# Moving the layer-0 FFN gating front end (transposes, logits, exponent) ahead of the layer-1 LoRA weight folds, with a new PSUM bank assignment

A Trainium2 kernel in raw Bass, reviewed for correctness before it was run.

## The reference

~~~python
import numpy as np
import jax
import jax.numpy as jnp
def _softmax(x, axis=-1):
    return jax.nn.softmax(x, axis=axis)
def _gelu(x):
    return jax.nn.gelu(x, approximate=True)
def _silu(x):
    return jax.nn.silu(x)
def _sigmoid(x):
    return jax.nn.sigmoid(x)
def _layernorm(x, axis=-1, eps=1e-05):
    m = jnp.mean(x, axis=axis, keepdims=True)
    v = jnp.var(x, axis=axis, keepdims=True)
    return (x - m) / jnp.sqrt(v + eps)
def _scatter_add(tgt, idx, src, axis=0):
    return tgt.at[idx].add(src)
def _segment_sum(src, seg, n):
    return jax.ops.segment_sum(src, seg, n)
kernel_name = 'mk_xattn_ffn_d2_seqx_r8_2e4a65'
def setup_inputs(seed: int=0):
    np.random.seed(seed)
    _w = jnp.asarray
    def _rec_inputs():
        import jax
        import jax.numpy as jnp
        _rk = jax.random.key(seed)
        x = -0.000125 + 0.9999 * jax.random.normal(jax.random.fold_in(_rk, 1), (16, 128, 128), jnp.float32)
        _lenS = 128 - jax.random.randint(jax.random.fold_in(_rk, 7), (16,), 0, max(1, 128 // 4) + 1, jnp.int32)
        _lenS2 = 128 - jax.random.randint(jax.random.fold_in(_rk, 8), (16,), 0, max(1, 128 // 4) + 1, jnp.int32)
        _ctx_768P = jax.random.normal(jax.random.fold_in(_rk, 11), (16, 16, 96), jnp.float32)
        _ctx_768c = jax.random.dirichlet(jax.random.fold_in(_rk, 511), 0.3 * jnp.ones((16,), jnp.float32), (16, 128))
        _ctx_768t = jnp.einsum('bsk,bkd->bsd', _ctx_768c, _ctx_768P)
        _ctx_768t = _ctx_768t * jax.lax.rsqrt(jnp.mean(jnp.square(_ctx_768t)) + 1e-12) * 0.953939
        ctx_768 = 0.00272024 + 0.999456 * (_ctx_768t + 0.3 * jax.random.normal(jax.random.fold_in(_rk, 611), (16, 128, 96), jnp.float32))
        return (x, ctx_768)
    x, ctx_768 = _rec_inputs()
    def _L0_xattn_setup():
        import jax, jax.numpy as jnp
        import numpy as np
        N_HEADS = 16
        DIM_EMBED = 128
        DIM_CROSS = 96
        DIM_HEAD = DIM_EMBED // N_HEADS
        key = jax.random.key(seed)
        ks = jax.random.split(key, 10)
        B, Sq, Sk = (8, 512, 77)
        s_e = 1.0 / np.sqrt(DIM_EMBED)
        s_c = 1.0 / np.sqrt(DIM_CROSS)
        return {'x': jax.random.normal(ks[0], (B, Sq, DIM_EMBED), jnp.float32), 'y': jax.random.normal(ks[1], (B, Sk, DIM_CROSS), jnp.float32), 'wq': jax.random.normal(ks[2], (DIM_EMBED, DIM_EMBED), jnp.float32) * s_e, 'bq': jax.random.normal(ks[3], (DIM_EMBED,), jnp.float32) * 0.01, 'wk': jax.random.normal(ks[4], (DIM_CROSS, DIM_EMBED), jnp.float32) * s_c, 'bk': jax.random.normal(ks[5], (DIM_EMBED,), jnp.float32) * 0.01, 'wv': jax.random.normal(ks[6], (DIM_CROSS, DIM_EMBED), jnp.float32) * s_c, 'bv': jax.random.normal(ks[7], (DIM_EMBED,), jnp.float32) * 0.01, 'wo': jax.random.normal(ks[8], (DIM_EMBED, DIM_EMBED), jnp.float32) * s_e, 'bo': jax.random.normal(ks[9], (DIM_EMBED,), jnp.float32) * 0.01}
    _L0_xattn_all = _L0_xattn_setup()
    _L0_xattn_in = {k: v for k, v in _L0_xattn_all.items() if k in ('wq', 'bq', 'wk', 'bk', 'wv', 'bv', 'wo', 'bo')}
    del _L0_xattn_all
    def _L0_ffn_setup():
        import jax, jax.numpy as jnp
        import numpy as np
        key = jax.random.key(seed)
        k1, k2, k3 = jax.random.split(key, 3)
        B, T, D, E = (4, 256, 128, 8)
        x = jax.random.normal(k1, (B, T, D), dtype=jnp.float32)
        gate_w = jax.random.normal(k2, (E, D), dtype=jnp.float32) * (1.0 / np.sqrt(D))
        bound = float(np.sqrt(6.0 / (D + D)))
        We = jax.random.uniform(k3, (E, D, D), dtype=jnp.float32, minval=-bound, maxval=bound)
        return {'x': x, 'gate_w': gate_w, 'We': We}
    _L0_ffn_all = _L0_ffn_setup()
    _L0_ffn_in = {k: v for k, v in _L0_ffn_all.items() if k in ('gate_w', 'We')}
    del _L0_ffn_all
    def _L1_xattn_setup():
        import jax, jax.numpy as jnp
        import numpy as np
        HEADS = 16
        DIM_HEAD = 64
        RANK = 32
        LORA_W = 1.0
        IPA_SCALE = 1.0
        IPA_TOKENS = 4
        SCALE = DIM_HEAD ** (-0.5)
        def _split_heads(t):
            b, n, _ = t.shape
            return t.reshape(b, n, HEADS, DIM_HEAD).transpose(0, 2, 1, 3)
        def _merge_heads(t):
            b, h, n, d = t.shape
            return t.transpose(0, 2, 1, 3).reshape(b, n, h * d)
        def _attention(q_in, k_in, v_in):
            q = _split_heads(q_in)
            k = _split_heads(k_in)
            v = _split_heads(v_in)
            s = jnp.einsum('bhid,bhjd->bhij', q, k) * SCALE
            p = jax.nn.softmax(s, axis=-1)
            o = jnp.einsum('bhij,bhjd->bhid', p, v)
            return _merge_heads(o)
        def _lora(t, down, up, alpha):
            return t @ down @ up * (LORA_W * alpha[0] / RANK)
        key = jax.random.key(seed)
        ks = jax.random.split(key, 20)
        B, N, QD, CD, ID = (8, 512, 128, 96, HEADS * DIM_HEAD)
        CTX = 77 + IPA_TOKENS
        s = 0.02
        return {'x': jax.random.normal(ks[0], (B, N, QD), jnp.float32), 'context': jax.random.normal(ks[1], (B, CTX, CD), jnp.float32), 'Wq': jax.random.normal(ks[2], (QD, ID), jnp.float32) * s, 'Wk': jax.random.normal(ks[3], (CD, ID), jnp.float32) * s, 'Wv': jax.random.normal(ks[4], (CD, ID), jnp.float32) * s, 'Wo': jax.random.normal(ks[5], (ID, QD), jnp.float32) * s, 'bo': jnp.zeros((QD,), jnp.float32), 'q_down': jax.random.normal(ks[6], (QD, RANK), jnp.float32) * s, 'q_up': jax.random.normal(ks[7], (RANK, ID), jnp.float32) * s, 'q_alpha': jnp.ones((1,), jnp.float32) * RANK, 'k_down': jax.random.normal(ks[8], (CD, RANK), jnp.float32) * s, 'k_up': jax.random.normal(ks[9], (RANK, ID), jnp.float32) * s, 'k_alpha': jnp.ones((1,), jnp.float32) * RANK, 'v_down': jax.random.normal(ks[10], (CD, RANK), jnp.float32) * s, 'v_up': jax.random.normal(ks[11], (RANK, ID), jnp.float32) * s, 'v_alpha': jnp.ones((1,), jnp.float32) * RANK, 'o_down': jax.random.normal(ks[12], (ID, RANK), jnp.float32) * s, 'o_up': jax.random.normal(ks[13], (RANK, QD), jnp.float32) * s, 'o_alpha': jnp.ones((1,), jnp.float32) * RANK, 'Wk_ipa': jax.random.normal(ks[14], (CD, ID), jnp.float32) * s, 'Wv_ipa': jax.random.normal(ks[15], (CD, ID), jnp.float32) * s}
    _L1_xattn_all = _L1_xattn_setup()
    _L1_xattn_in = {k: v for k, v in _L1_xattn_all.items() if k in ('Wq', 'Wk', 'Wv', 'Wo', 'bo', 'q_down', 'q_up', 'q_alpha', 'k_down', 'k_up', 'k_alpha', 'v_down', 'v_up', 'v_alpha', 'o_down', 'o_up', 'o_alpha', 'Wk_ipa', 'Wv_ipa')}
    del _L1_xattn_all
    def _L1_ffn_setup():
        import jax, jax.numpy as jnp
        import numpy as np
        import math
        B, S, D = (4, 256, 128)
        E, DFF = (16, 256)
        CAP_FACTOR = 2.0
        ROUTER_HIDDEN = 128
        CAPACITY = int(math.ceil(S * CAP_FACTOR / E))
        key = jax.random.key(seed)
        ks = jax.random.split(key, 6)
        def uinit(k, shape, fan_in):
            bound = math.sqrt(3.0) * math.sqrt(1.0 / 3.0) / math.sqrt(fan_in)
            return jax.random.uniform(k, shape, jnp.float32, -bound, bound)
        return {'hidden_states': jax.random.normal(ks[0], (B, S, D), jnp.float32), 'router_w1': jax.random.normal(ks[1], (D, ROUTER_HIDDEN), jnp.float32) / math.sqrt(D), 'router_w2': jax.random.normal(ks[2], (ROUTER_HIDDEN, E), jnp.float32) / math.sqrt(ROUTER_HIDDEN), 'w1': uinit(ks[3], (E, D, DFF), D), 'w2': uinit(ks[4], (E, D, DFF), D), 'w3': uinit(ks[5], (E, DFF, D), DFF)}
    _L1_ffn_all = _L1_ffn_setup()
    _L1_ffn_in = {k: v for k, v in _L1_ffn_all.items() if k in ('router_w1', 'router_w2', 'w1', 'w2', 'w3')}
    del _L1_ffn_all
    return {'x': x, 'ctx_768': ctx_768, 'L0_xattn_wq': _L0_xattn_in['wq'], 'L0_xattn_bq': _L0_xattn_in['bq'], 'L0_xattn_wk': _L0_xattn_in['wk'], 'L0_xattn_bk': _L0_xattn_in['bk'], 'L0_xattn_wv': _L0_xattn_in['wv'], 'L0_xattn_bv': _L0_xattn_in['bv'], 'L0_xattn_wo': _L0_xattn_in['wo'], 'L0_xattn_bo': _L0_xattn_in['bo'], 'L0_ffn_gate_w': _L0_ffn_in['gate_w'], 'L0_ffn_We': _L0_ffn_in['We'], 'L1_xattn_Wq': _L1_xattn_in['Wq'], 'L1_xattn_Wk': _L1_xattn_in['Wk'], 'L1_xattn_Wv': _L1_xattn_in['Wv'], 'L1_xattn_Wo': _L1_xattn_in['Wo'], 'L1_xattn_bo': _L1_xattn_in['bo'], 'L1_xattn_q_down': _L1_xattn_in['q_down'], 'L1_xattn_q_up': _L1_xattn_in['q_up'], 'L1_xattn_q_alpha': _L1_xattn_in['q_alpha'], 'L1_xattn_k_down': _L1_xattn_in['k_down'], 'L1_xattn_k_up': _L1_xattn_in['k_up'], 'L1_xattn_k_alpha': _L1_xattn_in['k_alpha'], 'L1_xattn_v_down': _L1_xattn_in['v_down'], 'L1_xattn_v_up': _L1_xattn_in['v_up'], 'L1_xattn_v_alpha': _L1_xattn_in['v_alpha'], 'L1_xattn_o_down': _L1_xattn_in['o_down'], 'L1_xattn_o_up': _L1_xattn_in['o_up'], 'L1_xattn_o_alpha': _L1_xattn_in['o_alpha'], 'L1_xattn_Wk_ipa': _L1_xattn_in['Wk_ipa'], 'L1_xattn_Wv_ipa': _L1_xattn_in['Wv_ipa'], 'L1_ffn_router_w1': _L1_ffn_in['router_w1'], 'L1_ffn_router_w2': _L1_ffn_in['router_w2'], 'L1_ffn_w1': _L1_ffn_in['w1'], 'L1_ffn_w2': _L1_ffn_in['w2'], 'L1_ffn_w3': _L1_ffn_in['w3']}
def reference(x, ctx_768, L0_xattn_wq, L0_xattn_bq, L0_xattn_wk, L0_xattn_bk, L0_xattn_wv, L0_xattn_bv, L0_xattn_wo, L0_xattn_bo, L0_ffn_gate_w, L0_ffn_We, L1_xattn_Wq, L1_xattn_Wk, L1_xattn_Wv, L1_xattn_Wo, L1_xattn_bo, L1_xattn_q_down, L1_xattn_q_up, L1_xattn_q_alpha, L1_xattn_k_down, L1_xattn_k_up, L1_xattn_k_alpha, L1_xattn_v_down, L1_xattn_v_up, L1_xattn_v_alpha, L1_xattn_o_down, L1_xattn_o_up, L1_xattn_o_alpha, L1_xattn_Wk_ipa, L1_xattn_Wv_ipa, L1_ffn_router_w1, L1_ffn_router_w2, L1_ffn_w1, L1_ffn_w2, L1_ffn_w3):
    import jax
    import jax.numpy as jnp
    def _L0_xattn_ref(x, y, wq, bq, wk, bk, wv, bv, wo, bo):
        import jax, jax.numpy as jnp
        import numpy as np
        N_HEADS = 16
        DIM_EMBED = 128
        DIM_CROSS = 96
        DIM_HEAD = DIM_EMBED // N_HEADS
        B, Sq, E = x.shape
        H, D = (N_HEADS, DIM_HEAD)
        q = (x @ wq + bq).reshape(B, Sq, H, D).transpose(0, 2, 1, 3)
        k = (y @ wk + bk).reshape(B, -1, H, D).transpose(0, 2, 1, 3)
        v = (y @ wv + bv).reshape(B, -1, H, D).transpose(0, 2, 1, 3)
        scores = jnp.einsum('bhqd,bhkd->bhqk', q, k) / jnp.sqrt(jnp.asarray(D, x.dtype))
        attn = jax.nn.softmax(scores, axis=-1)
        out = jnp.einsum('bhqk,bhkd->bhqd', attn, v)
        out = out.transpose(0, 2, 1, 3).reshape(B, Sq, E)
        return out @ wo + bo
    def _L0_ffn_ref(x, gate_w, We):
        import jax, jax.numpy as jnp
        import numpy as np
        top_k = 2
        logits = jnp.einsum('btd,ed->bte', x, gate_w)
        top_val, top_idx = jax.lax.top_k(logits, top_k)
        top_w = jax.nn.softmax(top_val, axis=-1)
        y_all = jnp.einsum('btd,edm->btem', x, We)
        x_experts = jnp.take_along_axis(y_all, top_idx[..., None], axis=2)
        out = jnp.sum(x_experts * top_w[..., None], axis=2)
        return out
    def _L1_xattn_ref(x, context, Wq, Wk, Wv, Wo, bo, q_down, q_up, q_alpha, k_down, k_up, k_alpha, v_down, v_up, v_alpha, o_down, o_up, o_alpha, Wk_ipa, Wv_ipa):
        import jax, jax.numpy as jnp
        import numpy as np
        HEADS = 16
        DIM_HEAD = 64
        RANK = 32
        LORA_W = 1.0
        IPA_SCALE = 1.0
        IPA_TOKENS = 4
        SCALE = DIM_HEAD ** (-0.5)
        def _split_heads(t):
            b, n, _ = t.shape
            return t.reshape(b, n, HEADS, DIM_HEAD).transpose(0, 2, 1, 3)
        def _merge_heads(t):
            b, h, n, d = t.shape
            return t.transpose(0, 2, 1, 3).reshape(b, n, h * d)
        def _attention(q_in, k_in, v_in):
            q = _split_heads(q_in)
            k = _split_heads(k_in)
            v = _split_heads(v_in)
            s = jnp.einsum('bhid,bhjd->bhij', q, k) * SCALE
            p = jax.nn.softmax(s, axis=-1)
            o = jnp.einsum('bhij,bhjd->bhid', p, v)
            return _merge_heads(o)
        def _lora(t, down, up, alpha):
            return t @ down @ up * (LORA_W * alpha[0] / RANK)
        q_in = x @ Wq + _lora(x, q_down, q_up, q_alpha)
        end = context.shape[1] - IPA_TOKENS
        org_ctx = context[:, :end, :]
        ipa_ctx = context[:, end:, :]
        k_in = org_ctx @ Wk + _lora(org_ctx, k_down, k_up, k_alpha)
        v_in = org_ctx @ Wv + _lora(org_ctx, v_down, v_up, v_alpha)
        out = _attention(q_in, k_in, v_in)
        ipa_k = ipa_ctx @ Wk_ipa
        ipa_v = ipa_ctx @ Wv_ipa
        out_ipa = _attention(q_in, ipa_k, ipa_v)
        out = out + IPA_SCALE * out_ipa
        return out @ Wo + bo + _lora(out, o_down, o_up, o_alpha)
    def _L1_ffn_ref(hidden_states, router_w1, router_w2, w1, w2, w3):
        import jax, jax.numpy as jnp
        import numpy as np
        import math
        B, S, D = (4, 256, 128)
        E, DFF = (16, 256)
        CAP_FACTOR = 2.0
        ROUTER_HIDDEN = 128
        CAPACITY = int(math.ceil(S * CAP_FACTOR / E))
        b, s, d = hidden_states.shape
        e = w1.shape[0]
        cap = CAPACITY
        router_logits = jax.nn.silu(hidden_states @ router_w1) @ router_w2
        expert_probs = jax.nn.softmax(router_logits.transpose(0, 2, 1), axis=-1)
        expert_weights, token_indices = jax.lax.top_k(expert_probs, cap)
        expert_weights = expert_weights / (expert_weights.sum(-1, keepdims=True) + 1e-09)
        expert_inputs = jax.vmap(lambda h, i: h[i])(hidden_states, token_indices)
        gate = jax.nn.silu(jnp.einsum('becd,edf->becf', expert_inputs, w1))
        value = jnp.einsum('becd,edf->becf', expert_inputs, w2)
        expert_out = jnp.einsum('becf,efd->becd', gate * value, w3)
        weighted = expert_out * expert_weights[..., None]
        def combine(idx, vals):
            return jnp.zeros((s, d), vals.dtype).at[idx.reshape(-1)].add(vals.reshape(-1, d))
        output = jax.vmap(combine)(token_indices, weighted)
        return output
    x = x + _L0_xattn_ref(_layernorm(x, axis=-1), ctx_768, L0_xattn_wq, L0_xattn_bq, L0_xattn_wk, L0_xattn_bk, L0_xattn_wv, L0_xattn_bv, L0_xattn_wo, L0_xattn_bo)
    x = x + _L0_ffn_ref(_layernorm(x, axis=-1), L0_ffn_gate_w, L0_ffn_We)
    x = x + _L1_xattn_ref(_layernorm(x, axis=-1), ctx_768, L1_xattn_Wq, L1_xattn_Wk, L1_xattn_Wv, L1_xattn_Wo, L1_xattn_bo, L1_xattn_q_down, L1_xattn_q_up, L1_xattn_q_alpha, L1_xattn_k_down, L1_xattn_k_up, L1_xattn_k_alpha, L1_xattn_v_down, L1_xattn_v_up, L1_xattn_v_alpha, L1_xattn_o_down, L1_xattn_o_up, L1_xattn_o_alpha, L1_xattn_Wk_ipa, L1_xattn_Wv_ipa)
    x = x + _L1_ffn_ref(_layernorm(x, axis=-1), L1_ffn_router_w1, L1_ffn_router_w2, L1_ffn_w1, L1_ffn_w2, L1_ffn_w3)
    return x
_drawn_inputs = setup_inputs
def setup_inputs(seed=0):
    import zlib
    import numpy as np
    out = dict(_drawn_inputs(seed))
    spreads = {'L1_xattn_bo': (0.0, 0.1)}
    factors = {'L0_xattn_bq': 3.415,
     'L0_xattn_bk': 8.0,
     'L1_xattn_Wq': 8.0,
     'L1_xattn_Wk': 8.0,
     'L1_xattn_q_down': 8.0,
     'L1_xattn_q_up': 8.0,
     'L1_xattn_k_down': 8.0,
     'L1_xattn_k_up': 8.0,
     'L1_xattn_v_down': 8.0,
     'L1_xattn_v_up': 8.0,
     'L1_xattn_o_down': 6.69,
     'L1_xattn_o_up': 6.362,
     'L1_xattn_Wk_ipa': 8.0,
     'L1_ffn_router_w1': 8.0,
     'L1_ffn_router_w2': 8.0,
     'L1_ffn_w1': 8.0,
     'L1_ffn_w2': 8.0,
     'L1_ffn_w3': 8.0}
    for name, (base, spread) in spreads.items():
        noise = np.random.default_rng([zlib.crc32(name.encode()), seed]).standard_normal(out[name].shape)
        drawn = base * np.exp(spread * noise) if base else spread * noise
        out[name] = jnp.asarray(drawn.astype(out[name].dtype))
    for name, factor in factors.items():
        out[name] = (out[name] * factor).astype(out[name].dtype)
    return out
~~~

## The kernel before

This version passed the check below.

Parts that the change does not touch are left out, as marked.

~~~python
from contextlib import ExitStack
import concourse.bass as bass
from concourse import mybir
F32 = mybir.dt.float32
BF16 = mybir.dt.bfloat16
I32 = mybir.dt.int32
ALU = mybir.AluOpType
ACT = mybir.ActivationFunctionType
X = mybir.AxisListType.X
B, S, D = 16, 128, 128
C = 96
H = 16
D0 = D // H
D1 = 64
ID = H * D1
RANK = 32
IPA = 4
ORG = S - IPA
E0 = 8
E1, F1 = 16, 256
EG = E1 // 4
CAP = 32
EPS = 1e-5
CH = 4
NCH = H // CH
BANK = 512
def named(make, prefix, names):
    return type(prefix, (), {name: make(f"{prefix}_{name}") for name in names.split()})
def after(eng, sem, value):
    if not isinstance(value, int) or value >= 1:
        eng.wait_ge(sem, value)
# ... lines 32 to 49 left out
def build_program(nc, T, out):
    with ExitStack() as ctx:
        def sb(name, shape, dt=F32):
            return ctx.enter_context(nc.sbuf_tensor(name, shape, dt))
        def sem(name):
            return ctx.enter_context(nc.semaphore(name))
        bank = [ctx.enter_context(nc.psum_tensor(f"bank{n}", [128, BANK], F32)) for n in range(8)]
        MAXB = bank[0]
        SCB = bank[1:3]
        OB = bank[3:5]
        PB = bank[5:7]
        TB = bank[7]
        def blocks(b_, rows=128):
            return b_[0:rows, :].rearrange("p (g n) -> p g n", g=CH)
        ident = sb("ident", [128, 128])
# ... lines 65 to 162 left out
        down_o = late.take([128, 8, RANK])
        up = late.take([RANK, 3, ID])
        up_o = late.take([RANK, D])
        ctx_ipa = late.take([B * IPA, C])
        assert late.at <= attn1_slots
# ... lines 168 to 193 left out
        ohw = wide.take([128, B, EG, 128])
        probs = sb("probs", [128, 2, 128])
        ex_max = sb("ex_max", [128, 2, 1])
        ex_sum = sb("ex_sum", [128, 2, 1])
        top = sb("top", [128, 2, CAP])
        top_at = sb("top_at", [128, 2, CAP], mybir.dt.uint32)
        top_at_f = sb("top_at_f", [128, 2, CAP])
        slot_at = sb("slot_at", [128, B, EG])
        slot_w = sb("slot_w", [128, B, EG])
        ipa_v_dram = nc.dram_tensor("ipa_v_scratch", (B, 2 * IPA, 8, D), F32, kind="Internal").ap()
        block = ctx.enter_context(nc.Block())
        made = named(sem, "made", "consts ident pick hmask vm0 vm1 ones")
        got = named(sem, "got", "x0 x ctx0 ctx attn0 ffn0 attn1 ipa route stored")
        ln = named(sem, "ln", "stats mv veps rstd")
        phase_end = sem("phase_end")
        A = named(sem, "a", "ctx_in xn tr xc_T qk qm km km_pool v q_sb k_sb v_sb q_bf k_bf smax maxed negT negT_sb "
                            "score exp pv rsum o oTr oT_sb proj x_new stats")
        F = named(sem, "f", "gate_tr gateT lower xn tr xT logit step ex slot y ys0 ys1 ysum x_new stats")
        W = named(sem, "w", "turned downT alpha zeros made taken out back")
        Z = named(sem, "z", "ctx_in xn tr xc_T x_bf k0 k1 k2 k3 v0 v1 k0_sb k1_sb k2_sb k3_sb v0_sb v1_sb k_bf "
                            "smax maxed negT negT_sb score exp pv rsum o oTr0 oTr1 oT_sb proj x_new stats "
                            "ipa_score ipa_step ipa_sub ipa_exp ipa_p ipa_turn ipa_pT")
        R = named(sem, "r", "wide count xn tr xT hid h logit step ex turned slot")
        G = named(sem, "g", "xn row turned oh got xg")
        X1 = named(sem, "x", "w0 w1 w2 w3 gv silu h eo eo_act eo_dve")
        w_in = (X1.w0, X1.w1, X1.w2, X1.w3)
        Y = named(sem, "y", "sum x_new stored")
        FOLDS = 19
        def fold_bank(s):
            return OB[s] if s < 2 else bank[(6, 7, 0, 5)[(s - 2) % 4]]
        def engines_meet(eng, n):
            eng.drain().then_inc(phase_end, 1)
            eng.wait_ge(phase_end, 5 * n)
        def act_exp(act, Z, keys, width, b, j):
            act.wait_ge(Z.score, b * NCH + j + 1)
            after(act, Z.pv, b * NCH + j - 1)
            act.activation(pT[0:keys, j % 2, :, :], blocks(SCB[j % 2], keys), ACT.Exp,
                           scale=float(width) ** -0.5).then_inc(Z.exp, 1)
        def dve_max(dve, Z, f, j, column, keys):
            dve.wait_ge(Z.smax, f * NCH + j + 1)
            after(dve, Z.negT, f)
            dve.tensor_reduce(negmax[:, column:column + CH], blocks(MAXB)[:, :, 0:keys], X, ALU.max,
                              negate=True).then_inc(Z.maxed, 1)
        def dve_negmaxT(dve, Z, f, uf, to):
            dve.wait_ge(Z.negT, f + 1)
            dve.tensor_copy(negmaxT[0:H, uf, :], to[0:H, 0:128]).then_inc(Z.negT_sb, 1)
        def dve_xn(dve, Z, b, u):
            dve.tensor_scalar(xn[:, u, :], x_all[:, b, :], mv[:, b, 0:1], rstd[:, b, :],
                              ALU.subtract, ALU.mult).then_inc(Z.xn, 1)
        def dve_residual(dve, Z, t, add):
            dve.tensor_tensor(x_all[:, t, :], add, x_all[:, t, :], ALU.add).then_inc(Z.x_new, 1)
            dve.wait_ge(Z.x_new, t + 1)
        def dve_stats(dve, Z, t):
            dve.bn_stats(stats[:, t, :], x_all[:, t, :]).then_inc(Z.stats, 1)
        def pe_transpose_in(pe, Z, to, f, uf, freed):
            pe.wait_ge(Z.xn, f + 1)
            pe.wait_ge(Z.ctx_in, f + 1)
            after(pe, Z.v_sb, freed)
            pe.transpose(to[:, 0:128], xn[:, uf, :], ident[:, :])
            pe.transpose(to[0:C, 128:256], ctx_in[:, uf, :], ident[:, :]).then_inc(Z.tr, 1)
        def act_transposed_in(act, Z, of, f, uf):
            act.wait_ge(Z.tr, f + 1)
            act.activation(xT[:, uf, :], of[:, 0:128], ACT.Copy).then_inc(Z.xc_T, 1)
            act.activation(cT[:, uf, :], of[0:C, 128:256], ACT.Copy).then_inc(Z.xc_T, 1)
        def empty_values(eng, u, made_vm):
            eng.memset(vm[:, u, :, :, :], 0.0).then_inc(made_vm, 1)
            eng.wait_ge(made_vm, 1)
            eng.memset(vm[:, u, :, :, 64:64 + D0], 1.0).then_inc(made_vm, 1)
        def pool_ctx(pool, Z, b, u):
            after(pool, Z.tr, b - 1)
            pool.tensor_copy(ctx_in[:, u, :], ctx_all[:, b, :]).then_inc(Z.ctx_in, 1)
        def experts(eng, first, body):
# ... lines 266 to 273 left out
        def eo_got(q, half, n):
            return bank[4 + 2 * (q % 2) + half][32 * n:32 * n + 32, 0:2 * D].rearrange("p (k d) -> p k d", k=2)
        def eo_rows(g, q, half, n):
            return eo_all[32 * q:32 * q + 32, :, :, :].rearrange("p (h k n) g d -> p h n g k d", h=2, k=2)[:, half, n, g, :, :]
        @block.sync
        def _(sp):
# ... lines 280 to 303 left out
            for n, (name, rows) in enumerate((("q", D), ("k", C), ("v", C))):
                sp.dma_start(down[0:rows, n, :], T[f"L1_xattn_{name}_down"]).then_inc(got.attn1, 16)
                sp.dma_start(up[:, n, :], T[f"L1_xattn_{name}_up"]).then_inc(got.attn1, 16)
            sp.dma_start(down_o[:, :, :], T["L1_xattn_o_down"].rearrange("(c p) r -> p c r", p=128)).then_inc(got.attn1, 16)
# ... lines 308 to 340 left out
        def _(pool):
            pool.memset(minus_half[:, :], -0.5).then_inc(made.consts, 1)
            pool.memset(ident[:, :], 0.0).then_inc(made.ident, 1)
            pool.memset(ident_bf[:, :], 0.0).then_inc(made.ident, 1)
            pool.wait_ge(made.ident, 2)
            for m in (ident, ident_bf):
                pool.affine_select(out=m[:, :], in_=m[:, :], compare_op=ALU.not_equal, fill=1.0, base=0,
                                   pattern=[[-1, 128]], channel_multiplier=1).then_inc(made.ident, 1)
            pool.memset(hmask[:, :], 1.0).then_inc(made.hmask, 1)
            for base, way in ((0, 1), (D0 - 1, -1)):
# ... lines 351 to 389 left out
            pool.affine_select(out=lower[:, :, :], in_=lower[:, :, :], compare_op=ALU.is_ge, fill=0.0, base=-1,
                               pattern=[[1, E0], [-1, E0]], channel_multiplier=0).then_inc(F.lower, 1)
            pool.wait_ge(W.made, 19)
            pool.memset(v1[:, :, :, D1:D1 + 1], 1.0)
# ... lines 394 to 415 left out
            def body(b, u):
                pool.wait_ge(R.tr, 4)
                after(pool, G.got, b - 1)
                pool.tensor_copy(xn[:, u, :], xn_all[:, b, :]).then_inc(G.xn, 1)
            body(0, 0)
            body(1, 1)
# ... lines 422 to 427 left out
        def _(dve):
# ... lines 429 to 498 left out
            dve.wait_ge(F.gate_tr, 1)
            dve.tensor_copy(gateT[:, :], TB[:, 0:E0]).then_inc(F.gateT, 1)
            dve.wait_ge(F.lower, 2)
            normalize(xn0, B - 2, B, 4, F.xn)
# ... lines 503 to 508 left out
            each, pairs = (128, B, E0), (128, B, E0, E0)
            dve.wait_ge(F.logit, 4)
            step(dve.tensor_copy(lg[:, :, :], PB[0][:, 0:B * E0].rearrange("p (b e) -> p b e", b=B)))
            step(dve.tensor_reduce(top0[:, :], lg[:, :, :], X, ALU.max))
# ... lines 513 to 520 left out
            step(dve.tensor_reduce(nbeat[:, :, :], beat[:, :, :, :], X, ALU.add))
            dve.wait_ge(F.ex, 1)
            step(dve.scalar_tensor_tensor(ew[:, :, :], nbeat[:, :, :], 1.5, ew[:, :, :], ALU.is_lt, ALU.mult))
            step(dve.tensor_reduce(wsum[:, :], ew[:, :, :], X, ALU.add))
# ... lines 525 to 581 left out
            def body(b, u):
# ... lines 583 to 587 left out
                if there(f):
                    ipa_scores(f, uo)
                    dve.wait_ge(Z.k0, f + 1)
                    dve.tensor_copy(kT[:, uo, 0:4, 0:ORG], blocks(PB[0])[:, :, 0:ORG]).then_inc(Z.k0_sb, 1)
                if there(b):
                    norm(b, u, 0)
                if there(f):
                    dve.wait_ge(Z.k2, f + 1)
                    dve.tensor_copy(kT[:, uo, 8:12, 0:ORG], blocks(PB[0])[:, :, 0:ORG]).then_inc(Z.k2_sb, 1)
                    ipa_norm(f, uo)
                if there(t):
# ... lines 599 to 612 left out
                if there(f):
                    dve_max(dve, Z, f, 1, CH, ORG)
                    dve_max(dve, Z, f, 2, 2 * CH, ORG)
                    dve.wait_ge(Z.ipa_turn, f + 1)
                    dve.tensor_copy(ipa_pT[0:H * IPA, uo, :], TB[0:H * IPA, 0:128]).then_inc(Z.ipa_pT, 1)
                    dve_max(dve, Z, f, 3, 3 * CH, ORG)
                if there(b):
# ... lines 620 to 631 left out
            for t in range(2):
                dve.wait_ge(R.logit, t + 1)
                ready()
                dve.tensor_reduce(ex_max[:, t, :], bank[4 + t][:, 0:128], X, ALU.max, negate=True).then_inc(R.step, 1)
            for t in range(2):
                dve.wait_ge(R.ex, t + 1)
                ready()
                dve.tensor_reduce(ex_sum[:, t, :], probs[:, t, :], X, ALU.add).then_inc(R.step, 1)
# ... lines 640 to 691 left out
            def gated(e, g, q):
                for c in range(2):
                    dve.wait_ge(X1.silu, 2 * e + c + 1)
                    dve.tensor_tensor(hs[:, q % 2, c, :], sg[:, c, :], bank[2 * c + 1][:, :], ALU.mult)\
                        .then_inc(X1.h, 1)
            def body(e, g, q):
# ... lines 698 to 709 left out
            with dve.Fori(0, B // 2) as i:
                for u in range(2):
                    b = i * 2 + u
                    dve.wait_ge(Y.sum, b + 1)
                    dve.tensor_tensor(x_all[:, b, :], bank[u][:, 0:D], x_all[:, b, :], ALU.add).then_inc(Y.x_new, 1)
        @block.scalar
        def _(act):
            act.preload_act_table(ACT.Exp)
            act.wait_ge(got.attn0, 16 * 8)
            act.wait_ge(made.hmask, 3)
            def body(b, u):
                f, uf = b + 1, 1 - u
                if there(f):
                    act_transposed_in(act, A, PB[1], f, uf)
                if there(b):
                    act_exp(act, A, S, D0, b, 0)
                if there(f):
                    act.wait_ge(A.qk, f + 1)
                    act.activation(qT[:, uf, :], PB[0][:, 0:128], ACT.Identity, bias=bq0[:, :])\
                        .then_inc(A.q_sb, 1)
                    act.activation(q_bf[:, uf, :], PB[0][:, 0:128], ACT.Identity, bias=bq0[:, :])\
                        .then_inc(A.q_bf, 1)
                    act.activation(kT[:, uf, 0, :], PB[0][:, 128:256], ACT.Identity, bias=bk0[:, :])\
                        .then_inc(A.k_sb, 1)
                    act.wait_ge(A.k_sb, f + 1)
                    for h in range(H // 2):
                        if h == 4 and there(b):
                            act_exp(act, A, S, D0, b, 1)
                        ins = act.activation(km_bf[:, uf, h, :], kT[:, uf, 0, :], ACT.Copy, scale=hmask[:, h:h + 1])
                        if h % CH == CH - 1:
                            ins.then_inc(A.km, 1)
                elif there(b):
                    act_exp(act, A, S, D0, b, 1)
                if there(b):
                    act_exp(act, A, S, D0, b, 2)
                    act_exp(act, A, S, D0, b, 3)
            pipelined(act, body)
            engines_meet(act, 1)
            act.wait_ge(got.attn1, 16 * 20)
            act.activation(alpha[:, :], alpha[:, :], ACT.Copy, scale=1.0 / RANK).then_inc(W.alpha, 1)
            act.wait_ge(W.alpha, 1)
            act.wait_ge(W.turned, 3)
            for n, rows in enumerate((D, C, C)):
                act.activation(downT[:, n, 0:rows], blocks(PB[0], RANK)[:, n, 0:rows], ACT.Copy,
                               scale=alpha[0:RANK, n:n + 1]).then_inc(W.downT, 1)
            for n in range(2):
                act.activation(downT[:, 3 + 4 * n:7 + 4 * n, :], blocks(SCB[n], RANK), ACT.Copy,
                               scale=alpha[0:RANK, 3:4]).then_inc(W.downT, 1)
            def take(s):
                act.wait_ge(W.made, s + 1)
                got_w = fold_bank(s)
                if s < 2:
                    to, got_w = wq1T[:, 4 * s:4 * s + 4, :], blocks(got_w)
                elif s < 4:
                    to = wk1T[:, 4 * (s - 2):4 * (s - 2) + 4, :]
                    got_w = got_w[:, 0:4 * C].rearrange("p (c k) -> p c k", c=4)
                elif s < 6:
                    to, got_w = wv1[:, 512 * (s - 4):512 * (s - 4) + 512], got_w[0:C, :]
                elif s < 8:
                    to, got_w = wo1[:, 4 * (s - 6):4 * (s - 6) + 4, :], blocks(got_w)
                elif s < 12:
                    n = s - 8
                    to = mT[:, :, :].rearrange("c (n g t) d -> c n t g d", n=2, t=2)[:, n // 2, n % 2, :, :]
                    got_w = blocks(got_w, C)
                elif s == 12:
                    to, got_w = ctx_ipaT[:, :], got_w[0:C, 0:B * IPA]
                elif s < 15:
                    if s == 13:
                        act.wait_ge(W.zeros, 2)
                    to, got_w = (ipa_kT, ipa_vT)[s - 13], got_w[:, :].rearrange("p (c b j) -> p c b j", c=8, b=B)
                    act.activation(to[0:64, :, :, 0, :], got_w[0:64, :, :, :], ACT.Copy)
                    to, got_w = to[64:128, :, :, 1, :], got_w[64:128, :, :, :]
                elif s < 17:
                    n = s - 15
                    to = ipa_k[:, :, 32 * n:32 * n + 32].rearrange("p b (c r) -> p c b r", c=4)
                    got_w = got_w[:, :].rearrange("p (c b r) -> p c b r", c=4, b=B)
                else:
                    to, got_w = ipa_v_rows[:, 4 * (s - 17):4 * (s - 17) + 4, :], blocks(got_w)
                act.activation(to, got_w, ACT.Copy).then_inc(W.taken, 1)
            take(0)
            take(1)
            for n in range(4):
                act.wait_ge(F.tr, n + 1)
                act.activation(xT0[:, 4 * n:4 * n + 4, :], blocks((TB, MAXB)[n % 2]), ACT.Copy).then_inc(F.xT, 1)
            act.wait_ge(F.step, 3)
            act.activation(ew[:, :, :], ew[:, :, :], ACT.Exp).then_inc(F.ex, 1)
            take(2)
            take(3)
            take(4)
            act.wait_ge(F.step, 12)
            for b in range(B):
                act.wait_ge(F.y, b + 1)
                after(act, F.ysum, b - 1)
                for e in range(E0 // 2):
                    act.activation(ys[:, b % 2, e, :], blocks((SCB, OB)[b % 2][0])[:, e, :], ACT.Copy,
                                   scale=ffn_w[:, b, e:e + 1]).then_inc(F.ys0, 1)
                if 5 + b < FOLDS:
                    take(5 + b)
            engines_meet(act, 2)
            def body(b, u):
                f, t, uo = b + 1, b - 1, 1 - u
                if there(f):
                    act_transposed_in(act, Z, TB, f, uo)
                    act.wait_ge(Z.xc_T, 2 * f + 1)
                    act.activation(x_bf[:, uo, :], xT[:, uo, :], ACT.Copy).then_inc(Z.x_bf, 1)
                if there(b):
                    act_exp(act, Z, ORG, D1, b, 0)
                if there(t):
                    for half, done in enumerate((Z.oTr0, Z.oTr1)):
                        act.wait_ge(done, t + 1)
                        act.activation(oT[:, uo, 4 * half:4 * half + 4, :], blocks(PB[half]), ACT.Copy)\
                            .then_inc(Z.oT_sb, 1)
                if there(b):
                    act_exp(act, Z, ORG, D1, b, 1)
                if there(f):
                    act.wait_ge(Z.ipa_sub, f + 1)
                    act.activation(ipa_s[:, uo, :, :], ipa_s[:, uo, :, :], ACT.Exp, scale=D1 ** -0.5)\
                        .then_inc(Z.ipa_exp, 1)
                    for n, (done, copied, other) in enumerate(((Z.k1, Z.k1_sb, Z.k0_sb), (Z.k3, Z.k3_sb, Z.k2_sb))):
                        act.wait_ge(done, f + 1)
                        act.activation(kT[:, uo, 8 * n + 4:8 * n + 8, 0:ORG], blocks(PB[1])[:, :, 0:ORG], ACT.Copy)\
                            .then_inc(copied, 1)
                        act.wait_ge(other, f + 1)
                        act.wait_ge(copied, f + 1)
                        after(act, Z.smax, (f - 1) * NCH)
                        act.activation(k_bf[:, uo, 8 * n:8 * n + 8, 0:ORG], kT[:, uo, 8 * n:8 * n + 8, 0:ORG], ACT.Copy)\
                            .then_inc(Z.k_bf, 1)
                if there(b):
                    act_exp(act, Z, ORG, D1, b, 2)
                if there(f):
                    act.wait_ge(Z.v1, f + 1)
                    act.activation(v1[0:ORG, uo, 8:16, 0:D1], PB[1][0:ORG, :].rearrange("p (h d) -> p h d", h=8),
                                   ACT.Copy).then_inc(Z.v1_sb, 1)
                if there(b):
                    act_exp(act, Z, ORG, D1, b, 3)
# ... lines 845 to 847 left out
            for n in range(4):
                act.wait_ge(R.tr, n + 1)
                act.activation(xT4[:, n, :, :], blocks(bank[n]), ACT.Copy).then_inc(R.xT, 1)
            for n in range(4):
                act.wait_ge(R.hid, n + 1)
                act.activation(hT4[:, n, :, :], blocks(bank[n]), ACT.Silu).then_inc(R.h, 1)
            act.preload_act_table(ACT.Exp)
            for t in range(2):
                act.wait_ge(R.step, t + 1)
                act.activation(probs[:, t, :], bank[4 + t][:, 0:128], ACT.Exp, bias=ex_max[:, t, :]).then_inc(R.ex, 1)
            def body(b, u):
                t = b - 1
                if there(b):
                    act.wait_ge(G.turned, b + 1)
                    after(act, G.got, b - 1)
                    act.activation(oh[:, u, 0:4, 0:128], blocks(bank[u]), ACT.Copy).then_inc(G.oh, 1)
                if there(t):
                    act.wait_ge(G.got, t + 1)
# ... lines 866 to 875 left out
            def silus(e, g, q):
                for c in range(2):
                    act.wait_ge(X1.gv, 2 * e + c + 1)
                    after(act, X1.h, 2 * e + c - 1)
                    act.activation(sg[:, c, :], bank[2 * c][:, :], ACT.Silu).then_inc(X1.silu, 1)
            def body(e, g, q):
                if there_expert(e + 1):
# ... lines 883 to 891 left out
        def _(pe):
            pe.wait_ge(made.ident, 4)
            pe.wait_ge(made.ones, 2)
            pe.wait_ge(got.attn0, 16 * 8)
# ... lines 896 to 917 left out
            def values(b, u, j):
# ... lines 919 to 921 left out
                if j == 0:
                    pe.wait_ge(A.v_sb, b + 1)
                    after(pe, A.o, b - 1)
                half = j // 2
                for g in range(CH):
# ... lines 927 to 931 left out
            def body(b, u):
                f, t, uo = b + 1, b - 1, 1 - u
                if there(f):
                    pe_transpose_in(pe, A, PB[1], f, uo, f)
                if there(b):
                    scores(b, u, 0)
                if there(f):
                    pe.wait_ge(A.xc_T, 2 * f + 2)
                    after(pe, A.km, 2 * f)
                    pe.matmul(PB[0][:, 0:128], wq0[:, :], xT[:, uo, :], start=True, stop=True)
                    pe.matmul(PB[0][:, 128:256], wk0[:, :], cT[:, uo, :], start=True, stop=True).then_inc(A.qk, 1)
                    pe.matmul(PB[1][:, 0:D], cT[:, uo, :], wv0[:, :], start=True, stop=True).then_inc(A.v, 1)
                if there(b):
                    scores(b, u, 1)
                if there(t):
                    pe.wait_ge(A.o, t + 1)
                    if there(f):
                        after(pe, A.negT_sb, f)
                    pe.matmul(TB[:, 0:D], o0T[0:64, uo, 0, :], wo0[0:64, 0, :], start=True, stop=False)
                    pe.matmul(TB[:, 0:D], o0T[:, uo, 1, :], wo0[:, 1, :], start=False, stop=True).then_inc(A.proj, 1)
                if there(b):
                    values(b, u, 0)
                if there(f):
                    maxima(f, uo, 0)
                if there(b):
                    scores(b, u, 2)
                if there(f):
                    maxima(f, uo, 1)
                if there(b):
                    values(b, u, 1)
                if there(f):
                    maxima(f, uo, 2)
                if there(b):
                    scores(b, u, 3)
                if there(f):
                    maxima(f, uo, 3)
                if there(b):
                    values(b, u, 2)
                if there(f):
                    after(pe, A.x_new, f - 1)
                    pe.wait_ge(A.maxed, f * NCH + NCH)
                    pe.matmul(TB[0:H, 0:128], negmax[:, 0:H], ident_bf[:, :], start=True, stop=True)\
                        .then_inc(A.negT, 1)
                if there(b):
                    values(b, u, 3)
            pipelined(pe, body)
            engines_meet(pe, 1)
            pe.wait_ge(got.ffn0, 32)
            pe.transpose(TB[:, 0:E0], gate_in[:, :], ident[0:E0, 0:E0]).then_inc(F.gate_tr, 1)
            pe.wait_ge(got.attn1, 16 * 20)
            for n, rows in enumerate((D, C, C)):
                mm = pe.transpose(PB[0][0:RANK, 128 * n:128 * n + rows], down[0:rows, n, :], ident[0:rows, 0:rows])
            mm.then_inc(W.turned, 1)
            for n in range(2):
                for c in range(4):
                    mm = pe.transpose(blocks(SCB[n], RANK)[:, c, :], down_o[:, 4 * n + c, :], ident[:, :])
                mm.then_inc(W.turned, 1)
            def turned_weights(n, w, part, rows, to):
                for c in range(4):
                    block_c = slice(128 * (4 * n + c), 128 * (4 * n + c) + 128)
                    pe.matmul(to[:, rows * c:rows * c + rows], w[:, block_c], ident[0:rows, 0:rows], start=True, stop=False)
                    mm = pe.matmul(to[:, rows * c:rows * c + rows], up[:, part, block_c], downT[:, part, 0:rows],
                                   start=False, stop=True)
                return mm
            def fold(s):
                to = fold_bank(s)
                if s >= 6:
                    pe.wait_ge(W.taken, s - 3)
                if s < 2:
                    mm = turned_weights(s, wq1, 0, D, to)
                elif s < 4:
                    mm = turned_weights(s - 2, wk1, 1, C, to)
                elif s < 6:
                    part = slice(512 * (s - 4), 512 * (s - 4) + 512)
                    pe.matmul(to[0:C, :], ident[0:C, 0:C], wv1[:, part], start=True, stop=False)
                    mm = pe.matmul(to[0:C, :], downT[:, 2, 0:C], up[:, 2, part], start=False, stop=True)
                elif s < 8:
                    for c in range(4):
                        n = 4 * (s - 6) + c
                        pe.matmul(blocks(to)[:, c, :], ident[:, :], wo1[:, n, :], start=True, stop=False)
                        mm = pe.matmul(blocks(to)[:, c, :], downT[:, 3 + n, :], up_o[:, :], start=False, stop=True)
                elif s < 12:
                    n = s - 8
                    rows = slice(D1 * (n % 2), D1 * (n % 2) + D1)
                    for g in range(CH):
                        c = CH * (n // 2) + g
                        mm = pe.matmul(blocks(to, C)[:, g, :], wk1T[rows, c, :], wq1T[rows, c, :], start=True, stop=True)
                elif s == 12:
                    mm = pe.transpose(to[0:C, 0:B * IPA], ctx_ipa[:, :], ident[0:B * IPA, 0:B * IPA])
                elif s < 15:
                    pe.wait_ge(W.taken, 13)
                    for c in range(8):
                        mm = pe.matmul(to[:, 64 * c:64 * c + 64], (wki, wvi)[s - 13][:, 128 * c:128 * c + 128],
                                       ctx_ipaT[:, :], start=True, stop=True)
                elif s < 17:
                    pe.wait_ge(W.taken, 14)
                    for c in range(4):
                        n = 4 * (s - 15) + c
                        mm = pe.matmul(blocks(to)[:, c, :], wq1T[:, n, :], ipa_kT[:, n, :, :, :], start=True, stop=True)
                else:
                    pe.wait_ge(W.taken, 15)
                    for c in range(4):
                        n = 4 * (s - 17) + c
                        mm = pe.matmul(blocks(to)[:, c, :], ipa_vT[:, n, :, :, :], wo1[:, n, :], start=True, stop=True)
                mm.then_inc(W.made, 1)
            pe.wait_ge(W.downT, 5)
            fold(0)
            fold(1)
            pe.wait_ge(F.gateT, 1)
            def logits(n):
                pe.wait_ge(F.xT, n + 1)
                for b in range(4 * n, 4 * n + 4):
                    mm = pe.matmul(PB[0][:, E0 * b:E0 * b + E0], xT0[:, b, :], gateT[:, :], start=True, stop=True)
                mm.then_inc(F.logit, 1)
            for n in range(4):
                pe.wait_ge(F.xn, 4 * n + 4)
                after(pe, F.xT, n - 1)
                for k in range(4):
                    mm = pe.transpose(blocks((TB, MAXB)[n % 2])[:, k, :], xn0[:, 4 * n + k, :], ident[:, :])
                mm.then_inc(F.tr, 1)
                if n >= 1:
                    logits(n - 1)
            logits(3)
            pe.wait_ge(F.xT, 4)
            fold(2)
            fold(3)
            fold(4)
            pe.wait_ge(F.step, 1)
            for b in range(B):
                if b >= 2:
                    pe.wait_ge(F.ys0, 4 * (b - 1))
                    pe.wait_ge(F.ys1, b - 1)
                for half in range(2):
                    mm = pe.matmul(blocks((SCB, OB)[b % 2][half]), xT0[:, b, :], we[:, 4 * half:4 * half + 4, :],
                                   start=True, stop=True)
                mm.then_inc(F.y, 1)
                if 5 + b < FOLDS:
                    fold(5 + b)
            engines_meet(pe, 2)
            def maxima(f, uf, j):
                if j == 0:
                    pe.wait_ge(Z.x_bf, f + 1)
                pe.wait_ge(Z.k_bf, 2 * f + 1 + j // 2)
                after(pe, Z.maxed, f * NCH + j)
                pe.matmul(blocks(MAXB)[:, :, 0:ORG], x_bf[:, uf, :], k_bf[:, uf, CH * j:CH * j + CH, 0:ORG],
                          start=True, stop=True).then_inc(Z.smax, 1)
            def scores(b, u, j):
                if j == 0:
                    for s in (Z.negT_sb, Z.k0_sb, Z.k1_sb, Z.k2_sb, Z.k3_sb):
                        pe.wait_ge(s, b + 1)
                after(pe, Z.exp, b * NCH + j - 1)
                for g in range(CH):
                    h = CH * j + g
                    to = blocks(SCB[j % 2], ORG)[:, g, :]
                    pe.matmul(to, pick[0:H, h, 0:ORG], negmaxT[0:H, u, :], start=True, stop=False)
                    mm = pe.matmul(to, kT[:, u, h, 0:ORG], xT[:, u, :], start=False, stop=True)
                mm.then_inc(Z.score, 1)
            def values(b, u, j):
                pe.wait_ge(Z.exp, b * NCH + j + 1)
                if j == 0:
                    pe.wait_ge(Z.v0_sb, b + 1)
                    pe.wait_ge(Z.v1_sb, b + 1)
                after(pe, Z.o, b * NCH + j - 1)
                for g in range(CH):
                    mm = pe.matmul(OB[j % 2][:, (D1 + 1) * g:(D1 + 1) * (g + 1)], pT[0:ORG, j % 2, g, :],
                                   v1[0:ORG, u, CH * j + g, :], start=True, stop=True)
                mm.then_inc(Z.pv, 1)
            def keys(n, uf, f, done, freed_by):
                after(pe, *freed_by)
                for g in range(CH):
                    mm = pe.matmul(blocks(PB[n % 2])[:, g, 0:ORG], mT[:, CH * n + g, :], cT[:, uf, 0:ORG],
                                   start=True, stop=True)
                mm.then_inc(done, 1)
            def body(b, u):
                f, t, uo = b + 1, b - 1, 1 - u
                if there(f):
                    pe.wait_ge(Z.xn, f + 1)
                    pe.wait_ge(Z.ctx_in, f + 1)
                    after(pe, Z.ipa_pT, f)
                    pe.transpose(TB[:, 0:128], xn[:, uo, :], ident[:, :])
                    pe.transpose(TB[0:C, 128:256], ctx_in[:, uo, :], ident[:, :]).then_inc(Z.tr, 1)
                if there(b):
                    scores(b, u, 0)
# ... lines 1115 to 1138 left out
                if there(t):
# ... lines 1140 to 1144 left out
                    if isinstance(t, int) and t == 0:
                        pe.wait_ge(W.back, 16 * 8)
                    pe.matmul(TB[:, 0:D], ipa_pT[:, uo, :], ipa_v[:, t, :], start=False, stop=True).then_inc(Z.proj, 1)
                if there(b):
                    scores(b, u, 2)
# ... lines 1150 to 1173 left out
                if there(f):
                    pe.wait_ge(Z.maxed, f * NCH + NCH)
                    pe.matmul(MAXB[0:H, 0:128], negmax[:, 0:H], ident_bf[:, :], start=True, stop=True).then_inc(Z.negT, 1)
            pipelined(pe, body)
            engines_meet(pe, 3)
            pe.wait_ge(R.wide, 2)
            for n in range(4):
                pe.wait_ge(R.xn, 4 * n + 4)
                for k in range(4):
                    mm = pe.transpose(blocks(bank[n])[:, k, :], xn_all[:, 4 * n + k, :], ident[:, :])
                mm.then_inc(R.tr, 1)
            for n in range(4):
                pe.wait_ge(R.xT, n + 1)
                pe.matmul(bank[n][:, :], rw1[:, :], xT4[:, n, :, :], start=True, stop=True).then_inc(R.hid, 1)
            for b in range(B):
                pe.wait_ge(R.h, b // 4 + 1)
                mm = pe.matmul(bank[4 + b // 8][:, 0:128], rw2_of(b), hT4[:, b // 4, b % 4, :],
                               start=(b % 8 == 0), stop=(b % 8 == 7))
                if b % 8 == 7:
                    mm.then_inc(R.logit, 1)
            ident4 = ident[:, :].rearrange("p (b g q) -> p q b g", b=8, g=EG)
            for t in range(2):
# ... lines 1196 to 1201 left out
            def body(b, u):
# ... lines 1203 to 1210 left out
                if there(t):
                    pe.wait_ge(G.oh, t + 1)
                    pe.wait_ge(G.xn, t + 1)
                    after(pe, G.xg, t - 1)
                    pe.matmul(bank[2 + (1 - u)][:, :], xn[:, 1 - u, :], oh[:, 1 - u, 0:4, 0:128], start=True, stop=True)\
# ... lines 1216 to 1251 left out
def kernel(**inputs):
# ... lines 1253 to 1257 left out
    for name, value in inputs.items():
        a = _np.ascontiguousarray(value)
        arrays[f"in_{name}_dram"] = a
        tensors[name] = nc.dram_tensor(f"in_{name}_dram", a.shape, mybir.dt.from_np(a.dtype), kind="ExternalInput").ap()
    out = nc.dram_tensor("out_0_dram", (B, S, D), F32, kind="ExternalOutput").ap()
# ... lines 1263 to 1266 left out
~~~

## The change

The layer-0 FFN router is a long serial chain on VectorE, and its inputs depend only on the normalized activations. The change starts it right after the first phase barrier. The four groups of transposes get four separate banks (`turn_bank`), so they need not wait for one another's evacuation, and the logits follow at once. The LoRA down-projection transposes move to `PB[1]`, because `PB[0]` now holds the logits. The weight folds then run on TensorE while VectorE does the top-2 selection.

~~~diff
--- before.py
+++ after.py
@@ -217,8 +217,9 @@
         G = named(sem, "g", "xn row turned oh got xg")
         X1 = named(sem, "x", "w0 w1 w2 w3 gv silu h eo eo_act eo_dve")
         w_in = (X1.w0, X1.w1, X1.w2, X1.w3)
         Y = named(sem, "y", "sum x_new stored")
+        turn_bank = [bank[n] for n in (0, 3, 4, 7)]
         FOLDS = 19
         def fold_bank(s):
             return OB[s] if s < 2 else bank[(6, 7, 0, 5)[(s - 2) % 4]]
         def engines_meet(eng, n):
@@ -744,14 +745,19 @@
                     act_exp(act, A, S, D0, b, 2)
                     act_exp(act, A, S, D0, b, 3)
             pipelined(act, body)
             engines_meet(act, 1)
+            for n in range(4):
+                act.wait_ge(F.tr, n + 1)
+                act.activation(xT0[:, 4 * n:4 * n + 4, :], blocks(turn_bank[n]), ACT.Copy).then_inc(F.xT, 1)
+            act.wait_ge(F.step, 3)
+            act.activation(ew[:, :, :], ew[:, :, :], ACT.Exp).then_inc(F.ex, 1)
             act.wait_ge(got.attn1, 16 * 20)
             act.activation(alpha[:, :], alpha[:, :], ACT.Copy, scale=1.0 / RANK).then_inc(W.alpha, 1)
             act.wait_ge(W.alpha, 1)
             act.wait_ge(W.turned, 3)
             for n, rows in enumerate((D, C, C)):
-                act.activation(downT[:, n, 0:rows], blocks(PB[0], RANK)[:, n, 0:rows], ACT.Copy,
+                act.activation(downT[:, n, 0:rows], blocks(PB[1], RANK)[:, n, 0:rows], ACT.Copy,
                                scale=alpha[0:RANK, n:n + 1]).then_inc(W.downT, 1)
             for n in range(2):
                 act.activation(downT[:, 3 + 4 * n:7 + 4 * n, :], blocks(SCB[n], RANK), ACT.Copy,
                                scale=alpha[0:RANK, 3:4]).then_inc(W.downT, 1)
@@ -787,13 +793,8 @@
                     to, got_w = ipa_v_rows[:, 4 * (s - 17):4 * (s - 17) + 4, :], blocks(got_w)
                 act.activation(to, got_w, ACT.Copy).then_inc(W.taken, 1)
             take(0)
             take(1)
-            for n in range(4):
-                act.wait_ge(F.tr, n + 1)
-                act.activation(xT0[:, 4 * n:4 * n + 4, :], blocks((TB, MAXB)[n % 2]), ACT.Copy).then_inc(F.xT, 1)
-            act.wait_ge(F.step, 3)
-            act.activation(ew[:, :, :], ew[:, :, :], ACT.Exp).then_inc(F.ex, 1)
             take(2)
             take(3)
             take(4)
             act.wait_ge(F.step, 12)
@@ -977,11 +978,26 @@
             pipelined(pe, body)
             engines_meet(pe, 1)
             pe.wait_ge(got.ffn0, 32)
             pe.transpose(TB[:, 0:E0], gate_in[:, :], ident[0:E0, 0:E0]).then_inc(F.gate_tr, 1)
+            def logits(n):
+                pe.wait_ge(F.xT, n + 1)
+                for b in range(4 * n, 4 * n + 4):
+                    mm = pe.matmul(PB[0][:, E0 * b:E0 * b + E0], xT0[:, b, :], gateT[:, :], start=True, stop=True)
+                mm.then_inc(F.logit, 1)
+            for n in range(4):
+                pe.wait_ge(F.xn, 4 * n + 4)
+                if n == 3:
+                    pe.wait_ge(F.gateT, 1)
+                    logits(0)
+                for k in range(4):
+                    mm = pe.transpose(blocks(turn_bank[n])[:, k, :], xn0[:, 4 * n + k, :], ident[:, :])
+                mm.then_inc(F.tr, 1)
+            for n in range(1, 4):
+                logits(n)
             pe.wait_ge(got.attn1, 16 * 20)
             for n, rows in enumerate((D, C, C)):
-                mm = pe.transpose(PB[0][0:RANK, 128 * n:128 * n + rows], down[0:rows, n, :], ident[0:rows, 0:rows])
+                mm = pe.transpose(PB[1][0:RANK, 128 * n:128 * n + rows], down[0:rows, n, :], ident[0:rows, 0:rows])
             mm.then_inc(W.turned, 1)
             for n in range(2):
                 for c in range(4):
                     mm = pe.transpose(blocks(SCB[n], RANK)[:, c, :], down_o[:, 4 * n + c, :], ident[:, :])
@@ -1033,27 +1049,12 @@
                     for c in range(4):
                         n = 4 * (s - 17) + c
                         mm = pe.matmul(blocks(to)[:, c, :], ipa_vT[:, n, :, :, :], wo1[:, n, :], start=True, stop=True)
                 mm.then_inc(W.made, 1)
+            pe.wait_ge(F.xT, 4)
             pe.wait_ge(W.downT, 5)
             fold(0)
             fold(1)
-            pe.wait_ge(F.gateT, 1)
-            def logits(n):
-                pe.wait_ge(F.xT, n + 1)
-                for b in range(4 * n, 4 * n + 4):
-                    mm = pe.matmul(PB[0][:, E0 * b:E0 * b + E0], xT0[:, b, :], gateT[:, :], start=True, stop=True)
-                mm.then_inc(F.logit, 1)
-            for n in range(4):
-                pe.wait_ge(F.xn, 4 * n + 4)
-                after(pe, F.xT, n - 1)
-                for k in range(4):
-                    mm = pe.transpose(blocks((TB, MAXB)[n % 2])[:, k, :], xn0[:, 4 * n + k, :], ident[:, :])
-                mm.then_inc(F.tr, 1)
-                if n >= 1:
-                    logits(n - 1)
-            logits(3)
-            pe.wait_ge(F.xT, 4)
             fold(2)
             fold(3)
             fold(4)
             pe.wait_ge(F.step, 1)
~~~

## The check

The check is the build for the chip, then a run in the instruction-level simulator with its race detector on. The run must end, and the outputs must be finite and agree with the reference within bounds. The ways it can end:

A. it passes
B. a data race: two accesses to the same memory (SBUF, PSUM or DRAM) that nothing orders, a PSUM bank conflict among them
C. a semaphore race: a wait that different increments can meet, or an increment or clear that is not ordered with a wait and can change what the wait sees
D. deadlock or hang: instructions wait on each other for ever, whether the build finds the cycle, the simulator stops, or the run times out
E. NaN or inf turns up in an output or on the way
F. wrong values: finite, but they differ from the reference by more than the check allows
G. a read of memory that was never written or still holds another tile's data, or an access out of bounds
H. the build refuses the kernel: no space, an operand or instruction that the hardware rules do not allow, or a check of the builder such as low-precision accumulation
I. the chip stops the program with an error

## The review, before the run

Bank map: MAXB=0, SCB=1,2, OB=3,4, PB=5,6, TB=7. `turn_bank` is 0, 3, 4, 7. `fold_bank` gives s=0→3, 1→4, 2→6, 3→7, 4→0, 5→5, 6→6.

**Deadlock.**
- PE needs `F.xn` 4, 8, 12, 16 and `F.gateT` 1 from DVE, and `F.xT` 1 from ACT before group 3. ACT needs only `F.tr` 1 for that, so this closes.
- ACT waits for `F.step` 3 before any LoRA work. That needs `F.logit` 4, which PE issues before its own `got.attn1` wait.
- `W.turned` 3 and `W.downT` 5 follow in order. No cycle is visible.

**Counts.** `F.tr`, `F.xT` and `F.logit` reach 4, `W.turned` 3 and `W.downT` 3+2=5, as before. Each has one incrementing engine, so no wait can be met by the wrong increment.

**Banks up to the folds.**
- Bank 7: the gate transpose is read by DVE into `gateT`. PE waits for `F.gateT` 1 before group 3 overwrites it. Safe.
- Banks 0, 3, 4: last used before `engines_meet(…, 1)`, which drains every engine. Safe.
- Bank 5: the logits are read by DVE's first `step`. fold(5) comes after `pe.wait_ge(F.step, 1)`. Safe.
- Bank 6: the down transposes are read by ACT into `downT`. fold(2) follows `W.downT` 5. Safe.
- Folds 0, 1, 3, 4 overwrite banks 3, 4, 7, 0 that held transposes. The moved `pe.wait_ge(F.xT, 4)` covers all four.
- Banks 1, 2: FFN trip b=0 writes SCB after `W.downT` 5. Safe.

**Banks 3 and 4 after folds 0 and 1.** This place deserves the least trust. fold(0) and fold(1) leave results in OB, and ACT reads them in `take(0)` and `take(1)`. The next PE writer is FFN trip b=1, `blocks((SCB, OB)[b % 2][half])`, which fills both OB banks.

PE's waits between fold(1) and that write are:
- folds 2 to 5: none, since `if s >= 6: pe.wait_ge(W.taken, s - 3)` skips them;
- `pe.wait_ge(F.step, 1)`;
- the trip's own guard, `if b >= 2`: skipped for b=1.

The first wait on `W.taken` is in fold(6), which is issued after the b=1 matmuls.

`F.step` 1 cannot stand in for it. ACT itself waits for `F.step` 3 before it reaches `take(0)`, so step 1 always precedes both takes.

In the old order ACT ran `take(0)`, `take(1)` and then the four `xT0` copies. PE's `wait_ge(F.xT, 4)` after the folds therefore also proved that both takes were done. Now the `xT0` copies precede the takes, and the wait sits before fold(0). It protects the transposes but says nothing about the takes.

ACT's reads of banks 3 and 4 are thus unordered with PE's b=1 writes. The Trainium skill's PSUM page says that two engines accessing one bank and quadrant together is a collision and must be guarded by a semaphore.

**Would it show?** In time, ACT probably finishes both takes while PE runs folds 2 to 5 and trip b=0, so the values may well be right. A detector that follows semaphore order still sees no path from take(0) or take(1) to the b=1 matmul. The exposed weights would be `wq1T`, the targets of folds 0 and 1.

**Later folds.** fold(6) waits for `W.taken` 3, so take(2) is out of bank 6. Trip b=3 is ordered after the takes through `F.ys0` 8, since ACT's scaling copies follow take(0) and take(1). Only b=1 is bare.

**Numerics, shapes, uninitialised reads.** `turn_bank[n]` goes through the same `blocks` view of [128, 4, 128]. `PB[1][0:RANK, 128*n:…]` is written and read with the same extents. The arithmetic is unchanged, and every column read was written.

Chances: A 5%, B 90%, C 1%, D 2%, E 0.3%, F 1%, G 0.3%, H 0.2%, I 0.2%.

Forecast: B.

## The result

The version failed with a data race.

~~~text
PsumBankConflict: PSUM bank conflict (core 0): PE WRITE(bank3) and the earlier Activation READ(bank3) both use PSUM bank 3, partitions 0-31, and nothing orders them: the earlier instruction is Activation instruction #284 and engine PE is only synchronized with Activation instructions through #283. Two engines may not access one 2048-byte PSUM bank within the same 32-partition quadrant at the same time, reads included and whether or not their bytes overlap (here partitions 0-127 on Activation and 0-127 on PE): the bank is one single-ported RAM per partition and the hardware does not arbitrate. On trn2 the NEFF runs to completion and NRT reports TRAINIUM_NC_ERROR_TYPE_PSUM_COLLISION (NRT_EXEC_COMPLETED_WITH_ERR, code 1004), a colliding read can return corrupted data and a colliding Activation or DVE write is mostly dropped; measured for every pairing of a PE write, an Activation read or write and a DVE read or write in one block, clean across quadrants and across banks. Order the two with a semaphore wait, or put them on different banks. (neuron-cc's scheduler fences such pairs, in a pass concourse does not run; Tile serializes the accesses to each PSUM bank.)
Prior Instruction I-2316 : ACT Activation wait:S[w_made]>=1 out=[dt.float32@wide_set+6144:[[8192, 128], [1, 512]]] in=[dt.float32@bank3_set:[[512, 128], [1, 512]], 0, 1, 0] func=ActivationFunctionType.Copy  update:S[w_taken]++1
Current Instruction I-3733 :  PE Matmult out=[dt.float32@bank3_set:[[512, 128], [1, 512]]] in=[dt.float32@early_set+11272:[[15872, 128], [1, 512]], dt.float32@early_set+2176:[[15872, 128], [1, 128]]] start_tensor_calc=True stop_tensor_calc=True tile_size=(128, 128) tile_position=(0, 0) 
~~~

## The repair

A later version passed the same check. Against the failing version:

~~~diff
--- before.py
+++ after.py
@@ -1051,18 +1051,19 @@
                         mm = pe.matmul(blocks(to)[:, c, :], ipa_vT[:, n, :, :, :], wo1[:, n, :], start=True, stop=True)
                 mm.then_inc(W.made, 1)
             pe.wait_ge(F.xT, 4)
             pe.wait_ge(W.downT, 5)
             fold(0)
             fold(1)
             fold(2)
             fold(3)
             fold(4)
+            pe.wait_ge(W.taken, 2)
             pe.wait_ge(F.step, 1)
             for b in range(B):
                 if b >= 2:
                     pe.wait_ge(F.ys0, 4 * (b - 1))
                     pe.wait_ge(F.ys1, b - 1)
                 for half in range(2):
                     mm = pe.matmul(blocks((SCB, OB)[b % 2][half]), xT0[:, b, :], we[:, 4 * half:4 * half + 4, :],
                                    start=True, stop=True)
                 mm.then_inc(F.y, 1)
~~~

## Why

**The fault.** PE overwrites bank 3 in the FFN loop with nothing ordering that write after ACT's read of the folded weights there.

`fold_bank(s)` returns `OB[s]` for s < 2. `fold(0)` therefore writes bank 3 and `fold(1)` bank 4. ACT copies them out in `take(0)` and `take(1)`, each ending in `.then_inc(W.taken, 1)`. The FFN loop writes `blocks((SCB, OB)[b % 2][half])`, so b=0 uses banks 1 and 2, and b=1 uses banks 3 and 4.

From `fold(0)` to the b=1 matmuls, PE waits on these:
- `fold(1)` to `fold(5)`: nothing, because `if s >= 6:` skips the wait on `W.taken`.
- `pe.wait_ge(F.step, 1)`: an early count. ACT waits for `F.step` 3 before it even reaches the downT copies, so this says nothing about the takes.
- The loop's guard `if b >= 2:` is skipped for b=0 and b=1.
- `fold(6)`, the first to wait on `W.taken`, is issued after the b=1 matmuls.

The last ACT progress that PE has waited for is therefore `pe.wait_ge(W.downT, 5)`, met by the last downT copy. In ACT's code the next activation is `take(0)`. This fits "only synchronized with Activation instructions through #283" with the offender at #284.

The printed operands agree. The prior instruction reads all 512 columns of bank 3, waits `S[w_made]>=1` and updates `w_taken`, which is `take(0)`. The current one is a 512-column matmul into bank 3 with a 128-column second operand and both start and stop set, which matches the FFN matmul. Only odd b with half 0 reaches bank 3. From b=2 on, `pe.wait_ge(F.ys0, 4 * (b - 1))` has put PE after ACT's b=0 copies, which follow both takes. So this is b=1.

**Why the old order was clean.** ACT ran `take(0)`, `take(1)`, then the `xT0` copies. PE's `pe.wait_ge(F.xT, 4)`, placed after both folds, thus also proved both takes done. The change moved the `xT0` copies ahead of the takes and that wait ahead of `fold(0)`. The semaphore and its count are the same, but the wait no longer covers the takes.

**The repair.** It is one line: `pe.wait_ge(W.taken, 2)` before the FFN loop. Each take increments `W.taken` once, and ACT runs takes in order, so the count 2 means `take(0)` and `take(1)` have both completed. This is a real cure, since it orders every read of banks 3 and 4 before the b=1 write. The tool named only bank 3, but bank 4 had the same gap, and the count 2 closes it too.

The wait cannot deadlock. The takes need `W.made` 1 and 2, from folds that PE has already issued, and, as far as the printed code shows, everything ACT waits for earlier comes from work ahead of this point; the later version's passing check agrees. Placing it after `fold(4)` lets folds 2 to 4 overlap the takes, since they write banks 6, 7 and 0. The repair's hunk contains no other change, and the new bank map, the move to `PB[1]` and the early transposes all stay.

**Not settled.** No run shows whether the two accesses would overlap in time, or whether the failing version's values were right. A wait for `W.taken` 1 would order only bank 3 (not run).

## On a chip

It could do harm. The Trainium skill's PSUM page and the tool message say that an unordered PE write and ACT read in one bank and quadrant at the same time raise a collision error, with the run completing under status 1004, and that the read can return wrong data, here part of `wq1T`. Whether the two would meet in time is not shown: by the code, PE still has folds 1 to 5 and the b=0 matmuls to issue after `fold(0)`, so `take(0)` has a lead that nothing enforces.

## The review in hindsight

The review chose B and named the cause: banks 3 and 4, `take(0)` and `take(1)` against the b=1 FFN write. The deciding step was to list every PE wait between `fold(1)` and that write and ask what each proves about ACT. It then saw that in the old order `F.xT` 4 "therefore also proved that both takes were done", while now it "says nothing about the takes".

It also closed the tempting escape, that `F.step` 1 might order the two, by noting that ACT waits for `F.step` 3 first.

Its ordering of trip b=3 through `F.ys0` 8 is right; the b=2 wait for `F.ys0` 4 already suffices. The conclusion "Only b=1 is bare" stands.

## What to carry to other kernels

When work moves earlier on one engine, list what each wait on its semaphore used to prove through that engine's program order, because the wait may have covered instructions that now come after the increment. For each PSUM bank written again, find the wait that follows the last access by each other engine, and check the first trips of a loop whose guard starts only at a later trip. A wait on the reader's own completion count, as on `W.taken` here, does not depend on where the `xT0` copies stand, but its count must be checked again if the takes are reordered or their increments change.
